# A change to a kernel

A Trainium2 kernel in Tile. Each change is traced through the code before it is run; then its result is given, and at the end why.

## The inputs

From the reference program:

~~~python
kernel_name = 'mk_adj_preln_d2_adj_512_32636e'
def setup_inputs(seed: int = 0):
    np.random.seed(seed)
    _w = jnp.asarray
    def _rec_inputs():
        import jax
        import jax.numpy as jnp
        _gk = jax.random.key(seed)
        x = 7.22e-05 + 1 * jax.random.normal(jax.random.fold_in(_gk, 1), (64, 256, 512), jnp.float32)
        _w = (1.0 + jnp.arange(256, dtype=jnp.float32)) ** -0.5
        _w = _w / _w.mean()
        _pij = jnp.clip(0.015625 * _w[:, None] * _w[None, :], 0.0, 1.0)
        _a = jax.random.uniform(jax.random.fold_in(_gk, 2), (256, 256)) < _pij
        _a = jnp.logical_or(_a, jnp.eye(256, dtype=bool))
        adj = _a.astype(jnp.int32)
        return x, adj
    x, adj = _rec_inputs()
    def _L0_gnn_setup():
        import jax, jax.numpy as jnp
        import numpy as np
        B, N, D = (8, 2048, 512)
        NEG_SLOPE = 0.2
        key = jax.random.key(seed)
        k1, k2, k3, k4, k5 = jax.random.split(key, 5)
        x = jax.random.normal(k1, (B, N, D), dtype=jnp.float32)
        adj = jax.random.randint(k2, (N, N), 0, 2, dtype=jnp.int32)
        adj = jnp.maximum(adj, jnp.eye(N, dtype=jnp.int32))
        W = jax.random.normal(k3, (D, D), dtype=jnp.float32) * (1.0 / np.sqrt(D))
        a_src = jax.random.normal(k4, (D,), dtype=jnp.float32) * (1.0 / np.sqrt(D))
        a_dst = jax.random.normal(k5, (D,), dtype=jnp.float32) * (1.0 / np.sqrt(D))
        return {'x': x, 'adj': adj, 'W': W, 'a_src': a_src, 'a_dst': a_dst}
    _L0_gnn_all = _L0_gnn_setup()
    _L0_gnn_in = {k: v for k, v in _L0_gnn_all.items() if k in ('W', 'a_src', 'a_dst', )}
    del _L0_gnn_all
    def _L1_gnn_setup():
        import jax, jax.numpy as jnp
        import numpy as np
        D_MODEL = 512
        NUM_HEADS = 8
        D_HEAD = D_MODEL // NUM_HEADS
        B, N = (4, 2048)
        key = jax.random.key(seed)
        ks = jax.random.split(key, 10)
        s = 1.0 / np.sqrt(D_MODEL)
        inp = {'h': jax.random.normal(ks[0], (B, N, D_MODEL), dtype=jnp.float32), 'adj': jax.random.randint(ks[1], (N, N), 0, 2, dtype=jnp.int32), 'Wq': jax.random.uniform(ks[2], (D_MODEL, D_MODEL), jnp.float32, -s, s), 'bq': jax.random.uniform(ks[3], (D_MODEL,), jnp.float32, -s, s), 'Wk': jax.random.uniform(ks[4], (D_MODEL, D_MODEL), jnp.float32, -s, s), 'bk': jax.random.uniform(ks[5], (D_MODEL,), jnp.float32, -s, s), 'Wv': jax.random.uniform(ks[6], (D_MODEL, D_MODEL), jnp.float32, -s, s), 'bv': jax.random.uniform(ks[7], (D_MODEL,), jnp.float32, -s, s), 'Wo': jax.random.uniform(ks[8], (D_MODEL, D_MODEL), jnp.float32, -s, s), 'bo': jax.random.uniform(ks[9], (D_MODEL,), jnp.float32, -s, s)}
        return inp
    _L1_gnn_all = _L1_gnn_setup()
    _L1_gnn_in = {k: v for k, v in _L1_gnn_all.items() if k in ('Wq', 'bq', 'Wk', 'bk', 'Wv', 'bv', 'Wo', 'bo', )}
    del _L1_gnn_all
    return {
        "x": x,
        "adj": adj,
        "L0_gnn_W": _L0_gnn_in["W"],
        "L0_gnn_a_src": _L0_gnn_in["a_src"],
        "L0_gnn_a_dst": _L0_gnn_in["a_dst"],
        "L1_gnn_Wq": _L1_gnn_in["Wq"],
        "L1_gnn_bq": _L1_gnn_in["bq"],
        "L1_gnn_Wk": _L1_gnn_in["Wk"],
        "L1_gnn_bk": _L1_gnn_in["bk"],
        "L1_gnn_Wv": _L1_gnn_in["Wv"],
        "L1_gnn_bv": _L1_gnn_in["bv"],
        "L1_gnn_Wo": _L1_gnn_in["Wo"],
        "L1_gnn_bo": _L1_gnn_in["bo"],
    }
~~~

## The kernel

This version passes the check below.

~~~python
from contextlib import ExitStack
from functools import partial
import concourse.bass as bass
import concourse.tile as tile
from concourse import mybir
from concourse.masks import make_identity
from concourse._compat import with_exitstack
F32 = mybir.dt.float32
I32 = mybir.dt.int32
AF = mybir.ActivationFunctionType
ALU = mybir.AluOpType
AX = mybir.AxisListType
PSUM = bass.MemoryType.PSUM
P = 128
HEADS = 8
NEG_SLOPE = 0.2
EPS = 1e-5
MASKED = -3.0e38
FLOOR = -1.0e30
GB = 1
@with_exitstack
def kernel_body(
    ctx: ExitStack,
    tc: tile.TileContext,
    x: bass.AP,
    adj: bass.AP,
    w: bass.AP,
    a_src: bass.AP,
    a_dst: bass.AP,
    wqT: bass.AP,
    bq: bass.AP,
    wkT: bass.AP,
    bk: bass.AP,
    wvT: bass.AP,
    bv: bass.AP,
    woT: bass.AP,
    bo: bass.AP,
    out: bass.AP,
):
    nc = tc.nc
    B, N, D = x.shape
    NC = N // P
    DC = D // P
    NT = GB * NC
    TOK = NT * P
    G = B // GB
    DH = D // HEADS
    SCALE = 1.0 / DH**0.5
    assert D == 512 and N == 256 and B % GB == 0 and DH == 64
    const = ctx.enter_context(tc.tile_pool(name="const", bufs=1))
    dram = ctx.enter_context(tc.tile_pool(name="dram", bufs=1, space=bass.MemoryType.DRAM))
    x_rows = x.rearrange("b n d -> (b n) d")
    out_rows = out.rearrange("b n d -> (b n) d")
    def load_w(src, name):
        t = const.tile([P, DC, D], F32, tag=name, name=name)
        nc.sync.dma_start(t, src.rearrange("(c p) e -> p c e", p=P))
        return t
    def load_row(src, name):
        t = const.tile([P, D], F32, tag=name, name=name)
        nc.gpsimd.dma_start(t, bass.AP(tensor=src.tensor, offset=src.offset, ap=[[0, P], [1, D]]))
        return t
    def load_col(src, name):
        t = const.tile([P, DC], F32, tag=name, name=name)
        nc.gpsimd.dma_start(t, src.rearrange("(c p) -> p c", p=P))
        return t
    ident = const.tile([P, P], F32, tag="ident", name="ident")
    make_identity(nc, ident)
    ones = const.tile([P, P], F32, tag="ones", name="ones")
    nc.gpsimd.memset(ones, 1.0)
    minus_half = const.tile([P, NT], F32, tag="minus_half", name="minus_half")
    nc.gpsimd.memset(minus_half, -0.5)
    w_sb = load_w(w, "w_sb")
    a_src_c = load_col(a_src, "a_src_c")
    a_dst_c = load_col(a_dst, "a_dst_c")
    adj_sb = const.tile([P, NC, N], I32, tag="adj_sb", name="adj_sb")
    nc.gpsimd.dma_start(adj_sb, adj.rearrange("(c p) m -> p c m", p=P))
    wq_sb = load_w(wqT, "wq_sb")
    wk_sb = load_w(wkT, "wk_sb")
    wv_sb = load_w(wvT, "wv_sb")
    wo_sb = load_w(woT, "wo_sb")
    bq_c = load_col(bq, "bq_c")
    bk_c = load_col(bk, "bk_c")
    bv_c = load_col(bv, "bv_c")
    bo_b = load_row(bo, "bo_b")
    bqs_c = const.tile([P, DC], F32, tag="bqs_c", name="bqs_c")
    nc.vector.tensor_scalar_mul(bqs_c, bq_c, SCALE)
    def norm_stats(xt, nm, small):
        mv = small.tile([P, NT, 2], F32, tag="mv", name=f"mv{nm}")
        for t in range(NT):
            st = small.tile([P, 6], F32, tag="st", name=f"st{nm}_{t}")
            nc.vector.bn_stats(st, xt[:, t, :])
            nc.vector.bn_aggr(mv[:, t, :], st)
        ve = small.tile([P, NT], F32, tag="ve", name=f"ve{nm}")
        nc.vector.tensor_scalar_add(ve, mv[:, :, 1], EPS)
        rstd = small.tile([P, NT], F32, tag="rstd", name=f"rstd{nm}")
        nc.gpsimd.tensor_tensor(rstd, ve, minus_half, op=ALU.pow)
        return mv, rstd
    def project_rows(dst, hT, w_t, t):
        for c in range(DC):
            nc.tensor.matmul(
                dst, hT[:, c, t * P : (t + 1) * P], w_t[:, c, :], start=(c == 0), stop=(c == DC - 1)
            )
    def project_T(dst, hT, w_t, e):
        for c in range(DC):
            nc.tensor.matmul(
                dst, w_t[:, c, e * P : (e + 1) * P], hT[:, c, :], start=(c == 0), stop=(c == DC - 1)
            )
    flag = const.tile([1, 1], I32, tag="flag", name="flag")
    def bounded():
        big = ctx_b.enter_context(tc.tile_pool(name="big", bufs=2))
        work = ctx_b.enter_context(tc.tile_pool(name="work", bufs=2))
        small = ctx_b.enter_context(tc.tile_pool(name="small", bufs=3))
        ps_mm = ctx_b.enter_context(tc.tile_pool(name="ps_mm", bufs=4, space=PSUM))
        ps_sc = ctx_b.enter_context(tc.tile_pool(name="ps_sc", bufs=2, space=PSUM))
        ps_av = ctx_b.enter_context(tc.tile_pool(name="ps_av", bufs=1, space=PSUM))
        def bank(shape, name):
            return ps_mm.tile(shape, F32, tag="mm", name=name)
        xts, qkv = {}, {}
        late = []
        def load_group(g):
            xt = big.tile([P, NT, D], F32, tag="x", name=f"x_{g}", bufs=6)
            src = x_rows[g * TOK : (g + 1) * TOK, :].rearrange("(t p) d -> p t d", p=P)
            for t in range(0, NT, 2):
                nc.sync.dma_start(xt[:, t : t + 2, :], src[:, t : t + 2, :])
            xts[g] = xt
        load_group(0)
        wT = work.tile([P, DC, D], F32, tag="wT", name="wT", bufs=1)
        for e in range(DC):
            pt = bank([P, D], f"pwT_{e}")
            for c in range(DC):
                nc.tensor.transpose(
                    pt[:, c * P : (c + 1) * P], w_sb[:, c, e * P : (e + 1) * P], ident
                )
            (nc.scalar.copy if e % 2 else nc.vector.tensor_copy)(wT[:, e, :], pt)
        wa = {}
        for nm, col in (("src", a_src_c), ("dst", a_dst_c)):
            pa = bank([P, D], f"pwa_{nm}")
            for e in range(DC):
                nc.tensor.matmul(
                    pa,
                    col[:, e : e + 1].to_broadcast([P, P]),
                    wT[:, e, :],
                    start=(e == 0),
                    stop=(e == DC - 1),
                )
            wa[nm] = const.tile([P, D], F32, tag=f"wa_{nm}", name=f"wa_{nm}")
            nc.vector.tensor_copy(wa[nm], pa)
        adj_f = work.tile([P, NC, N], F32, tag="eb", name="adj_f")
        nc.vector.tensor_scalar(adj_f, adj_sb, 0.0, None, op0=ALU.not_equal)
        maskT = const.tile([P, NC, N], F32, tag="maskT", name="maskT")
        pm = bank([P, NC, N], "pmask")
        for m in range(NC):
            for c in range(NC):
                nc.tensor.transpose(
                    pm[:, m, c * P : (c + 1) * P], adj_f[:, c, m * P : (m + 1) * P], ident
                )
        nc.scalar.copy(maskT, pm)
        def constants():
            pb = bank([P, D], "pbias")
            for c in range(DC):
                nc.tensor.matmul(
                    pb,
                    bv_c[:, c : c + 1].to_broadcast([P, P]),
                    wo_sb[:, c, :],
                    start=(c == 0),
                    stop=(c == DC - 1),
                )
            nc.vector.tensor_add(bo_b, pb, bo_b)
            yield 3.5
            ok = const.tile([P, 2 * DC + 5], F32, tag="ok", name="ok")
            diag = const.tile([P, P], F32, tag="diag", name="diag")
            nc.vector.memset(diag, 0.0)
            nc.vector.memset(diag[0:DH, 0:DH], 1.0)
            nc.vector.memset(diag[DH:P, DH:P], 1.0)
            rows = const.tile([P, 2 * DC], F32, tag="rows", name="rows")
            for j in range(2 * DC):
                w_t, e = (wq_sb, wk_sb)[j // DC], j % DC
                pg = bank([P, P], f"pgram_{j}")
                for c in range(DC):
                    wc = w_t[:, c, e * P : (e + 1) * P]
                    nc.tensor.matmul(pg, wc, wc, start=(c == 0), stop=(c == DC - 1))
                gm = work.tile([P, P], F32, tag="gram", name=f"gram_{j}")
                nc.vector.tensor_mul(gm, pg, diag)
                yield 1.0
                pg = bank([P, P], f"pgram2_{j}")
                nc.tensor.matmul(pg, gm, gm, start=True, stop=True)
                gm = work.tile([P, P], F32, tag="gram", name=f"gram2_{j}")
                nc.vector.tensor_copy(gm, pg)
                yield 0.3
                pg = bank([P, P], f"pgram4_{j}")
                nc.tensor.matmul(pg, gm, gm, start=True, stop=True)
                ab = work.tile([P, P], F32, tag="gabs", name=f"gabs_{j}", bufs=1)
                nc.scalar.activation(ab, pg, AF.Abs, accum_out=rows[:, j : j + 1])
                yield 0.3
            nc.vector.tensor_scalar(ok[:, 0 : 2 * DC], rows, 0.66, None, op0=ALU.is_le)
            junk = work.tile([P, D], F32, tag="junk", name="junk_b")
            sq = const.tile([P, 4], F32, tag="sq", name="sq")
            nc.vector.memset(sq, 0.0)
            for j, nm in enumerate(("src", "dst")):
                nc.vector.scalar_tensor_tensor(
                    junk, wa[nm], 1.0, wa[nm], op0=ALU.mult, op1=ALU.mult, accum_out=sq[:, j : j + 1]
                )
            for j, src in enumerate((bq, bk)):
                row = work.tile([1, D], F32, tag="brow", name=f"brow_{j}", bufs=1)
                nc.gpsimd.dma_start(row, src.rearrange("(o e) -> o e", o=1))
                nc.vector.scalar_tensor_tensor(
                    junk[0:1, :], row, 1.0, row, op0=ALU.mult, op1=ALU.mult,
                    accum_out=sq[0:1, 2 + j : 3 + j],
                )
            nc.vector.tensor_scalar(ok[:, 2 * DC : 2 * DC + 2], sq[:, 0:2], 1.95, None, op0=ALU.is_le)
            nc.vector.tensor_scalar(ok[:, 2 * DC + 2 : 2 * DC + 4], sq[:, 2:4], 1.0, None, op0=ALU.is_le)
            big_v = const.tile([P, 1], F32, tag="big_v", name="big_v")
            sqv = work.tile([P, D], F32, tag="junk", name="junk_v")
            svs = const.tile([P, DC], F32, tag="svs", name="svs")
            for c in range(DC):
                nc.vector.scalar_tensor_tensor(
                    sqv, wv_sb[:, c, :], 1.0, wv_sb[:, c, :], op0=ALU.mult, op1=ALU.mult,
                    accum_out=svs[:, c : c + 1],
                )
            nc.vector.tensor_reduce(big_v, svs, AX.X, ALU.add)
            nc.vector.tensor_scalar(
                ok[:, 2 * DC + 4 : 2 * DC + 5], big_v, 1.0e8, None, op0=ALU.is_le
            )
            okm = const.tile([P, 1], F32, tag="okm", name="okm")
            nc.vector.tensor_reduce(okm, ok, AX.X, ALU.min)
            yield 0.0
            pk = bank([1, 1], "pok")
            nc.tensor.matmul(pk, okm, ones[:, 0:1], start=True, stop=True)
            nc.vector.tensor_scalar(flag, pk, P - 0.5, None, op0=ALU.is_lt)
            yield 0.2
        def layer0(g):
            if g + 1 < G:
                load_group(g + 1)
            xt = xts[g]
            mv, rstd = norm_stats(xt, f"0_{g}", small)
            nmr = small.tile([P, NT], F32, tag="nmr", name=f"nmr_{g}")
            nc.vector.scalar_tensor_tensor(
                nmr, mv[:, :, 0], -1.0, rstd, op0=ALU.mult, op1=ALU.mult
            )
            yield 0.0
            h = big.tile([P, NT, D], F32, tag="h", name=f"h_{g}", bufs=2)
            es = small.tile([P, NT], F32, tag="es", name=f"es_{g}")
            ed = small.tile([P, NT], F32, tag="ed", name=f"ed_{g}")
            for t in range(NT):
                nc.scalar.activation(
                    h[:, t, :], xt[:, t, :], AF.Relu, bias=nmr[:, t : t + 1], scale=rstd[:, t : t + 1]
                )
                for dst, a in ((es, "src"), (ed, "dst")):
                    junk = work.tile([P, D], F32, tag="junk", name=f"junk_{g}_{t}")
                    nc.vector.scalar_tensor_tensor(
                        junk, h[:, t, :], 1.0, wa[a], op0=ALU.mult, op1=ALU.mult,
                        accum_out=dst[:, t : t + 1],
                    )
                if t % 2:
                    yield 0.0
            pe = bank([P, TOK], f"pe_{g}")
            for t in range(NT):
                nc.tensor.transpose(
                    pe[:, t * P : (t + 1) * P], es[:, t : t + 1].to_broadcast([P, P]), ident
                )
            xs = work.tile([P, 2, TOK], F32, tag="xs", name=f"xs_{g}")
            xd = small.tile([P, 2, NT], F32, tag="xd", name=f"xd_{g}")
            for j, slope in enumerate((1.0, NEG_SLOPE)):
                nc.scalar.activation(xd[:, j, :], ed, AF.Exp, scale=slope)
                nc.scalar.activation(xs[:, j, :], pe, AF.Exp, scale=slope)
            yield 0.25
            em, esum = {}, {}
            for b in range(GB):
                cols = slice(b * N, (b + 1) * N)
                eb = work.tile([P, NC, N], F32, tag="eb", name=f"eb_{g}_{b}")
                for m in range(NC):
                    t = b * NC + m
                    e1 = work.tile([P, N], F32, tag="e1", name=f"e1_{g}_{t}")
                    nc.vector.tensor_scalar_mul(e1, xs[:, 0, cols], xd[:, 0, t : t + 1])
                    nc.vector.scalar_tensor_tensor(
                        eb[:, m, :], xs[:, 1, cols], xd[:, 1, t : t + 1], e1, op0=ALU.mult, op1=ALU.max
                    )
                em[b] = work.tile([P, NC, N], F32, tag="em", name=f"em_{g}_{b}")
                nc.gpsimd.tensor_tensor(em[b], eb, maskT, op=ALU.mult)
                esum[b] = work.tile([P, N], F32, tag="esum", name=f"esum_{g}_{b}")
                nc.gpsimd.tensor_tensor(esum[b], em[b][:, 0, :], em[b][:, 1, :], op=ALU.add)
                yield 0.0
            uT = big.tile([P, DC, TOK], F32, tag="uT", name=f"uT_{g}", bufs=1)
            rs = work.tile([P, TOK], F32, tag="rs", name=f"rs_{g}", bufs=1)
            ps = bank([P, TOK], f"ps_{g}")
            for b in range(GB):
                nc.tensor.matmul(
                    ps[:, b * N : (b + 1) * N], ones, esum[b], start=True, stop=True
                )
            nc.vector.tensor_scalar_max(rs, ps, 1e-38)
            nc.vector.reciprocal(rs, rs)
            yield 0.45
            for b in range(GB):
                for dp in range(0, DC, 2):
                    pu = bank([P, 2, N], f"pu_{g}_{b}_{dp}")
                    for d in range(2):
                        for m in range(NC):
                            nc.tensor.matmul(
                                pu[:, d, :],
                                h[:, b * NC + m, (dp + d) * P : (dp + d + 1) * P],
                                em[b][:, m, :],
                                start=(m == 0),
                                stop=(m == NC - 1),
                            )
                    nc.vector.tensor_mul(
                        uT[:, dp : dp + 2, b * N : (b + 1) * N],
                        pu,
                        rs[:, b * N : (b + 1) * N]
                        .rearrange("p (o n) -> p o n", o=1)
                        .to_broadcast([P, 2, N]),
                    )
                    yield 1.7
            for t in range(NT):
                po = bank([P, D], f"po0_{g}_{t}")
                project_rows(po, uT, w_sb, t)
                nc.vector.tensor_add(xt[:, t, :], po, xt[:, t, :])
                yield 3.43
        def projections(g):
            xt = xts[g]
            mv, rstd = norm_stats(xt, f"1_{g}", small)
            yield 0.0
            hT = big.tile([P, DC, TOK], F32, tag="hT", name=f"hT_{g}", bufs=1)
            for t in range(NT):
                xn = work.tile([P, D], F32, tag="xn", name=f"xn_{g}_{t}")
                nc.vector.tensor_scalar(
                    xn, xt[:, t, :], mv[:, t, 0:1], rstd[:, t : t + 1],
                    op0=ALU.subtract, op1=ALU.mult,
                )
                yield 0.0
                pt = bank([P, DC, P], f"pt_{g}_{t}")
                for c in range(DC):
                    nc.tensor.transpose(pt[:, c, :], xn[:, c * P : (c + 1) * P], ident)
                nc.scalar.activation(hT[:, :, t * P : (t + 1) * P], pt, AF.Relu)
                nc.gpsimd.tensor_tensor(xt[:, t, :], xt[:, t, :], bo_b, op=ALU.add)
                yield 0.44
            qT = big.tile([P, DC, TOK], F32, tag="qT", name=f"qT_{g}")
            kT = big.tile([P, DC, TOK], F32, tag="kT", name=f"kT_{g}")
            v = big.tile([P, NT, D], F32, tag="v", name=f"v_{g}")
            qkv[g] = qT, kT, v
            for e in range(DC):
                pq = bank([P, TOK], f"pq_{g}_{e}")
                project_T(pq, hT, wq_sb, e)
                nc.scalar.activation(
                    qT[:, e, :], pq, AF.Identity, bias=bqs_c[:, e : e + 1], scale=SCALE
                )
                yield 1.72
                pk = bank([P, TOK], f"pk_{g}_{e}")
                project_T(pk, hT, wk_sb, e)
                nc.vector.tensor_scalar_add(kT[:, e, :], pk, bk_c[:, e : e + 1])
                yield 1.72
            for t in range(NT):
                pv = bank([P, D], f"pv_{g}_{t}")
                project_rows(pv, hT, wv_sb, t)
                nc.scalar.copy(v[:, t, :], pv)
                yield 3.43
        def attention(g):
            xt = xts.pop(g)
            qT, kT, v = qkv.pop(g)
            probs, banks, aTs = {}, {}, {}
            units = [(b, e) for b in range(GB) for e in range(DC)]
            def scores(b, e):
                ex = work.tile([P, 2, NC, N], F32, tag="ex", name=f"ex_{g}_{b}_{e}")
                psc = [
                    ps_sc.tile([P, NC, N], F32, tag="sc", name=f"psc_{g}_{b}_{e}_{r}")
                    for r in range(2)
                ]
                for m in range(NC):
                    for r in range(2):
                        rows = slice(r * DH, (r + 1) * DH)
                        nc.tensor.matmul(
                            psc[r][:, m, :],
                            kT[rows, e, b * N + m * P : b * N + (m + 1) * P],
                            qT[rows, e, b * N : (b + 1) * N],
                            start=True,
                            stop=True,
                        )
                for r in range(2):
                    nc.scalar.activation(ex[:, r, :, :], psc[r], AF.Exp)
                pm = work.tile([P, 2, NC, N], F32, tag="pm", name=f"pm_{g}_{b}_{e}")
                for r in range(2):
                    nc.vector.tensor_mul(pm[:, r, :, :], ex[:, r, :, :], maskT)
                sm = work.tile([P, 2, N], F32, tag="sm", name=f"sm_{g}_{b}_{e}")
                nc.gpsimd.tensor_tensor(sm, pm[:, :, 0, :], pm[:, :, 1, :], op=ALU.add)
                probs[b, e] = pm, sm
            def values(b, e):
                pm, sm = probs.pop((b, e))
                i = e % 2
                if i == 0:
                    banks[b] = [
                        ps_av.tile([P, 2, N], F32, tag=tag, name=f"{tag}_{g}_{b}_{e}")
                        for tag in ("pav", "psm")
                    ]
                pav, psm = banks[b]
                for m in range(NC):
                    for r in range(2):
                        h = 2 * e + r
                        nc.tensor.matmul(
                            pav[r * DH : (r + 1) * DH, i, :],
                            v[:, b * NC + m, h * DH : (h + 1) * DH],
                            pm[:, r, m, :],
                            start=(m == 0),
                            stop=(m == NC - 1),
                        )
                for r in range(2):
                    nc.tensor.matmul(
                        psm[r * DH : (r + 1) * DH, i, :],
                        ones[:, 0:DH],
                        sm[:, r, :],
                        start=True,
                        stop=True,
                    )
                if i == 0:
                    return
                if e == 1:
                    aTs[b] = work.tile([P, DC, N], F32, tag="aT", name=f"aT_{g}_{b}")
                rc = work.tile([P, 2, N], F32, tag="rc", name=f"rc_{g}_{b}_{e}")
                nc.vector.reciprocal(rc, psm)
                nc.vector.tensor_mul(aTs[b][:, e - 1 : e + 1, :], pav, rc)
            def finish(t):
                b, c = divmod(t, NC)
                po = bank([P, D], f"po1_{g}_{t}")
                project_rows(po, aTs[b], wo_sb, c)
                nc.vector.tensor_add(xt[:, t, :], po, xt[:, t, :])
                row = (g * NT + t) * P
                nc.sync.dma_start(out_rows[row : row + P, :], xt[:, t, :])
            for n, unit in enumerate(units):
                scores(*unit)
                yield 0.9
                if late:
                    late.pop(0)()
                    yield 1.3 if n == 0 else 3.43
                if n:
                    values(*units[n - 1])
                    yield 1.3
            late.append(partial(values, *units[-1]))
            late.extend(partial(finish, t) for t in range(NT))
        stages = [
            [layer0, 11.5, 0.0],
            [projections, 21.5, 1.1],
            [attention, 15.7, 2.2],
        ]
        state = [dict(g=0, gen=None, done=0.0) for _ in stages]
        side = constants()
        while any(s["g"] < G for s in state):
            keys = []
            for k, s in enumerate(state):
                if s["g"] < G and (k == 0 or state[k - 1]["g"] > s["g"]):
                    keys.append((s["g"] + s["done"] / stages[k][1] + stages[k][2], k))
            _, k = min(keys)
            s = state[k]
            if s["gen"] is None:
                s["gen"], s["done"] = stages[k][0](s["g"]), 0.0
            cost = next(s["gen"], None)
            if cost is None:
                s["g"], s["gen"], s["done"] = s["g"] + 1, None, 0.0
            else:
                s["done"] += cost
            if k == 0 and side is not None and state[0]["g"] > 0:
                if next(side, None) is None:
                    side = None
        assert side is None
        for do in late:
            do()
    def general():
        big = ctx_g.enter_context(tc.tile_pool(name="gbig", bufs=1))
        work = ctx_g.enter_context(tc.tile_pool(name="gwork", bufs=2))
        small = ctx_g.enter_context(tc.tile_pool(name="gsmall", bufs=2))
        ps_mm = ctx_g.enter_context(tc.tile_pool(name="gps_mm", bufs=2, space=PSUM))
        ps_tr = ctx_g.enter_context(tc.tile_pool(name="gps_tr", bufs=2, space=PSUM))
        ps_sc = ctx_g.enter_context(tc.tile_pool(name="gps_sc", bufs=2, space=PSUM))
        a_src_b = big.tile([P, D], F32, tag="a_src_b", name="a_src_b")
        a_dst_b = big.tile([P, D], F32, tag="a_dst_b", name="a_dst_b")
        for t, src in ((a_src_b, a_src), (a_dst_b, a_dst)):
            nc.gpsimd.dma_start(
                t, bass.AP(tensor=src.tensor, offset=src.offset, ap=[[0, P], [1, D]])
            )
        mbias = big.tile([P, NC, N], F32, tag="mbias", name="mbias")
        nc.vector.tensor_scalar(mbias, adj_sb, 0.0, MASKED, op0=ALU.is_equal, op1=ALU.mult)
        def normed_T(xt, nm):
            mv, rstd = norm_stats(xt, nm, small)
            hT = big.tile([P, DC, TOK], F32, tag="ghT", name=f"ghT{nm}")
            for t in range(NT):
                xn = work.tile([P, D], F32, tag="gxn", name=f"gxn{nm}_{t}")
                nc.vector.tensor_scalar(
                    xn, xt[:, t, :], mv[:, t, 0:1], rstd[:, t : t + 1],
                    op0=ALU.subtract, op1=ALU.mult,
                )
                pt = ps_tr.tile([P, DC, P], F32, tag="gtr", name=f"gpt{nm}_{t}")
                for c in range(DC):
                    nc.tensor.transpose(pt[:, c, :], xn[:, c * P : (c + 1) * P], ident)
                nc.scalar.activation(hT[:, :, t * P : (t + 1) * P], pt, AF.Relu)
            return hT
        def numerators(z, nm, floor):
            nmx = small.tile([P, 1], F32, tag="gnmx", name=f"gnmx{nm}")
            nc.vector.tensor_reduce(nmx, z, AX.X, ALU.max)
            nc.vector.tensor_scalar(nmx, nmx, FLOOR, -1.0, op0=ALU.max, op1=ALU.mult)
            pr = work.tile([P, N], F32, tag="gpr", name=f"gpr{nm}")
            sm = small.tile([P, 1], F32, tag="gsm", name=f"gsm{nm}")
            nc.scalar.activation(pr, z, AF.Exp, bias=nmx, accum_out=sm)
            if floor:
                nc.vector.tensor_scalar_max(sm, sm, floor)
            rc = small.tile([P, 1], F32, tag="grc", name=f"grc{nm}")
            nc.vector.reciprocal(rc, sm)
            pp = ps_tr.tile([P, NC, P], F32, tag="gtr", name=f"gpp{nm}")
            for m in range(NC):
                nc.tensor.transpose(pp[:, m, :], pr[:, m * P : (m + 1) * P], ident)
            pT = work.tile([P, NC, P], F32, tag="gpT", name=f"gpT{nm}")
            nc.vector.tensor_copy(pT, pp)
            return pT, rc
        with tc.For_i(0, G * TOK, TOK) as at:
            xt = big.tile([P, NT, D], F32, tag="gx", name="gx")
            nc.sync.dma_start(
                xt, x_rows[bass.ds(at, TOK), :].rearrange("(t p) d -> p t d", p=P)
            )
            hT = normed_T(xt, "0")
            wh = big.tile([P, NT, D], F32, tag="gwh", name="gwh")
            es = small.tile([P, NT], F32, tag="ges", name="ges")
            ed = small.tile([P, NT], F32, tag="ged", name="ged")
            for t in range(NT):
                pw = ps_mm.tile([P, D], F32, tag="gmm", name=f"gpw_{t}")
                project_rows(pw, hT, w_sb, t)
                nc.scalar.copy(wh[:, t, :], pw)
                for dst, a in ((ed, a_dst_b), (es, a_src_b)):
                    junk = work.tile([P, D], F32, tag="gjunk", name=f"gjunk_{t}")
                    nc.vector.scalar_tensor_tensor(
                        junk, wh[:, t, :], 1.0, a, op0=ALU.mult, op1=ALU.mult,
                        accum_out=dst[:, t : t + 1],
                    )
            for b in range(GB):
                per = ps_tr.tile([P, N], F32, tag="gtr", name=f"gper_{b}")
                for c in range(NC):
                    t = b * NC + c
                    nc.tensor.transpose(
                        per[:, c * P : (c + 1) * P], ed[:, t : t + 1].to_broadcast([P, P]), ident
                    )
                for c in range(NC):
                    t = b * NC + c
                    z = work.tile([P, N], F32, tag="gz", name=f"gz_{t}")
                    nc.vector.scalar_tensor_tensor(
                        z, per, es[:, t : t + 1], mbias[:, c, :], op0=ALU.add, op1=ALU.add
                    )
                    nc.vector.scalar_tensor_tensor(z, z, NEG_SLOPE, z, op0=ALU.mult, op1=ALU.max)
                    pT, rc = numerators(z, f"0_{t}", 1e-30)
                    po = ps_mm.tile([P, D], F32, tag="gmm", name=f"gpo0_{t}")
                    for m in range(NC):
                        nc.tensor.matmul(
                            po, pT[:, m, :], wh[:, b * NC + m, :], start=(m == 0), stop=(m == NC - 1)
                        )
                    nc.vector.scalar_tensor_tensor(
                        xt[:, t, :], po, rc, xt[:, t, :], op0=ALU.mult, op1=ALU.add
                    )
            hT = normed_T(xt, "1")
            qT = big.tile([P, DC, TOK], F32, tag="gqT", name="gqT")
            kT = big.tile([P, DC, TOK], F32, tag="gkT", name="gkT")
            v = big.tile([P, NT, D], F32, tag="gv", name="gv")
            for e in range(DC):
                pq = ps_mm.tile([P, TOK], F32, tag="gmm", name=f"gpq_{e}")
                project_T(pq, hT, wq_sb, e)
                nc.scalar.activation(
                    qT[:, e, :], pq, AF.Identity, bias=bqs_c[:, e : e + 1], scale=SCALE
                )
                pk = ps_mm.tile([P, TOK], F32, tag="gmm", name=f"gpk_{e}")
                project_T(pk, hT, wk_sb, e)
                nc.vector.tensor_scalar_add(kT[:, e, :], pk, bk_c[:, e : e + 1])
            for t in range(NT):
                pv = ps_mm.tile([P, D], F32, tag="gmm", name=f"gpv_{t}")
                project_rows(pv, hT, wv_sb, t)
                nc.scalar.copy(v[:, t, :], pv)
            for t in range(NT):
                b, c = divmod(t, NC)
                nc.vector.tensor_add(xt[:, t, :], xt[:, t, :], bo_b)
                av = work.tile([P, D], F32, tag="gav", name=f"gav_{t}")
                for h in range(HEADS):
                    e, r = divmod(h, 2)
                    rows = slice(r * DH, (r + 1) * DH)
                    psc = ps_sc.tile([P, N], F32, tag="gsc", name=f"gpsc_{t}_{h}")
                    nc.tensor.matmul(
                        psc,
                        qT[rows, e, t * P : (t + 1) * P],
                        kT[rows, e, b * N : (b + 1) * N],
                        start=True,
                        stop=True,
                    )
                    z = work.tile([P, N], F32, tag="gz", name=f"gz1_{t}_{h}")
                    nc.vector.tensor_add(z, psc, mbias[:, c, :])
                    pT, rc = numerators(z, f"1_{t}_{h}", None)
                    pav = ps_sc.tile([P, DH], F32, tag="gav", name=f"gpav_{t}_{h}")
                    for m in range(NC):
                        nc.tensor.matmul(
                            pav,
                            pT[:, m, :],
                            v[:, b * NC + m, h * DH : (h + 1) * DH],
                            start=(m == 0),
                            stop=(m == NC - 1),
                        )
                    nc.vector.tensor_scalar_mul(av[:, h * DH : (h + 1) * DH], pav, rc)
                pa = ps_tr.tile([P, DC, P], F32, tag="gtr", name=f"gpa_{t}")
                for c in range(DC):
                    nc.tensor.transpose(pa[:, c, :], av[:, c * P : (c + 1) * P], ident)
                aT = work.tile([P, DC, P], F32, tag="gaT", name=f"gaT_{t}")
                nc.scalar.copy(aT, pa)
                po = ps_mm.tile([P, D], F32, tag="gmm", name=f"gpo1_{t}")
                project_rows(po, aT, wo_sb, 0)
                nc.vector.tensor_add(xt[:, t, :], po, xt[:, t, :])
            nc.sync.dma_start(
                out_rows[bass.ds(at, TOK), :].rearrange("(t p) d -> p t d", p=P), xt
            )
    with ExitStack() as ctx_b:
        with tc.manual_schedule(engines={mybir.EngineType.PE}):
            bounded()
    flag_dram = dram.tile([1, 1], I32, tag="flag_dram", name="flag_dram")
    nc.sync.dma_start(flag_dram, flag)
    unproven = nc.values_load(flag_dram[0:1, 0:1], min_val=0, max_val=1)
    with tc.If(unproven > 0):
        with ExitStack() as ctx_g:
            general()
_INS = [
    "x", "adj", "L0_gnn_W", "L0_gnn_a_src", "L0_gnn_a_dst", "L1_gnn_Wq", "L1_gnn_bq", "L1_gnn_Wk",
    "L1_gnn_bk", "L1_gnn_Wv", "L1_gnn_bv", "L1_gnn_Wo", "L1_gnn_bo",
]
_TRANSPOSED = {"L1_gnn_Wq", "L1_gnn_Wk", "L1_gnn_Wv", "L1_gnn_Wo"}
def kernel(**inputs):
    import numpy as _np
    import concourse.bacc as _bacc
    import concourse.tile as _tile
    from concourse import mybir as _mybir
    from concourse.bass_utils import run_bass_kernel_spmd as _run
    nc = _bacc.Bacc("TRN2", target_bir_lowering=False, num_devices=1)
    arrays, args = {}, []
    for name in _INS:
        a = _np.asarray(inputs[name])
        a = _np.ascontiguousarray(a.T if name in _TRANSPOSED else a)
        arrays[f"in_{name}_dram"] = a
        args.append(nc.dram_tensor(f"in_{name}_dram", a.shape, _mybir.dt.from_np(a.dtype), kind="ExternalInput").ap())
    shape = _np.asarray(inputs["x"]).shape
    args.append(nc.dram_tensor("out_0_dram", shape, _mybir.dt.float32, kind="ExternalOutput").ap())
    with _tile.TileContext(nc) as tc:
        kernel_body(tc, *args)
    r = _run(nc, [arrays], core_ids=[0])
    return r.results[0]["out_0_dram"]
~~~

## The check

Each version is built for the chip and then run in the instruction-level simulator with its race detector on. The run must end, and the outputs must be finite and agree with the reference within bounds. A version can fail by a data race, a semaphore race, a deadlock, NaN or inf, wrong values, a read of memory that it has not written, or a refusal by the build. The simulator fills memory that was never written with NaN and refuses most reads of bytes that still belong to an earlier tile. Tile gives a tile its slot at its first write; tiles of one tag take their slots in the order in which the code first writes them, while other ready work may be reordered; a deadlock over slots is found when the kernel is built.

## Change 1, to the kernel above

~~~diff
--- before.py
+++ after.py
@@ -18,6 +18,7 @@
 MASKED = -3.0e38
 FLOOR = -1.0e30
 GB = 1
+Q = 32
 @with_exitstack
 def kernel_body(
     ctx: ExitStack,
@@ -67,6 +68,10 @@
     make_identity(nc, ident)
     ones = const.tile([P, P], F32, tag="ones", name="ones")
     nc.gpsimd.memset(ones, 1.0)
+    half = const.tile([P, 2, Q], F32, tag="half", name="half")
+    nc.gpsimd.memset(half, 0.0)
+    for r in range(2):
+        nc.gpsimd.memset(half[:, r, r * (Q // 2) : (r + 1) * (Q // 2)], 1.0)
     minus_half = const.tile([P, NT], F32, tag="minus_half", name="minus_half")
     nc.gpsimd.memset(minus_half, -0.5)
     w_sb = load_w(w, "w_sb")
@@ -112,26 +117,26 @@
         small = ctx_b.enter_context(tc.tile_pool(name="small", bufs=3))
         ps_mm = ctx_b.enter_context(tc.tile_pool(name="ps_mm", bufs=4, space=PSUM))
         ps_sc = ctx_b.enter_context(tc.tile_pool(name="ps_sc", bufs=2, space=PSUM))
-        ps_av = ctx_b.enter_context(tc.tile_pool(name="ps_av", bufs=1, space=PSUM))
+        ps_av = ctx_b.enter_context(tc.tile_pool(name="ps_av", bufs=2, space=PSUM))
         def bank(shape, name):
             return ps_mm.tile(shape, F32, tag="mm", name=name)
         xts, qkv = {}, {}
         late = []
         def load_group(g):
-            xt = big.tile([P, NT, D], F32, tag="x", name=f"x_{g}", bufs=6)
+            xt = big.tile([P, NT, D], F32, tag="x", name=f"x_{g}", bufs=7)
             src = x_rows[g * TOK : (g + 1) * TOK, :].rearrange("(t p) d -> p t d", p=P)
             for t in range(0, NT, 2):
                 nc.sync.dma_start(xt[:, t : t + 2, :], src[:, t : t + 2, :])
             xts[g] = xt
         load_group(0)
-        wT = work.tile([P, DC, D], F32, tag="wT", name="wT", bufs=1)
+        wT = [big.tile([P, 2, D], F32, tag="uT", name=f"wT_{i}") for i in range(2)]
         for e in range(DC):
             pt = bank([P, D], f"pwT_{e}")
             for c in range(DC):
                 nc.tensor.transpose(
                     pt[:, c * P : (c + 1) * P], w_sb[:, c, e * P : (e + 1) * P], ident
                 )
-            (nc.scalar.copy if e % 2 else nc.vector.tensor_copy)(wT[:, e, :], pt)
+            (nc.scalar.copy if e % 2 else nc.vector.tensor_copy)(wT[e // 2][:, e % 2, :], pt)
         wa = {}
         for nm, col in (("src", a_src_c), ("dst", a_dst_c)):
             pa = bank([P, D], f"pwa_{nm}")
@@ -139,7 +144,7 @@
                 nc.tensor.matmul(
                     pa,
                     col[:, e : e + 1].to_broadcast([P, P]),
-                    wT[:, e, :],
+                    wT[e // 2][:, e % 2, :],
                     start=(e == 0),
                     stop=(e == DC - 1),
                 )
@@ -193,7 +198,7 @@
                 nc.scalar.activation(ab, pg, AF.Abs, accum_out=rows[:, j : j + 1])
                 yield 0.3
             nc.vector.tensor_scalar(ok[:, 0 : 2 * DC], rows, 0.66, None, op0=ALU.is_le)
-            junk = work.tile([P, D], F32, tag="junk", name="junk_b")
+            junk = work.tile([P, D], F32, tag="junk", name="junk_b", bufs=1)
             sq = const.tile([P, 4], F32, tag="sq", name="sq")
             nc.vector.memset(sq, 0.0)
             for j, nm in enumerate(("src", "dst")):
@@ -210,7 +215,7 @@
             nc.vector.tensor_scalar(ok[:, 2 * DC : 2 * DC + 2], sq[:, 0:2], 1.95, None, op0=ALU.is_le)
             nc.vector.tensor_scalar(ok[:, 2 * DC + 2 : 2 * DC + 4], sq[:, 2:4], 1.0, None, op0=ALU.is_le)
             big_v = const.tile([P, 1], F32, tag="big_v", name="big_v")
-            sqv = work.tile([P, D], F32, tag="junk", name="junk_v")
+            sqv = work.tile([P, D], F32, tag="junk", name="junk_v", bufs=1)
             svs = const.tile([P, DC], F32, tag="svs", name="svs")
             for c in range(DC):
                 nc.vector.scalar_tensor_tensor(
@@ -228,7 +233,8 @@
             nc.tensor.matmul(pk, okm, ones[:, 0:1], start=True, stop=True)
             nc.vector.tensor_scalar(flag, pk, P - 0.5, None, op0=ALU.is_lt)
             yield 0.2
-        def layer0(g):
+        nodes, edges, norms = {}, {}, {}
+        def normalize0(g):
             if g + 1 < G:
                 load_group(g + 1)
             xt = xts[g]
@@ -237,8 +243,8 @@
             nc.vector.scalar_tensor_tensor(
                 nmr, mv[:, :, 0], -1.0, rstd, op0=ALU.mult, op1=ALU.mult
             )
-            yield 0.0
-            h = big.tile([P, NT, D], F32, tag="h", name=f"h_{g}", bufs=2)
+            yield 1.0
+            h = big.tile([P, NT, D], F32, tag="h", name=f"h_{g}", bufs=3)
             es = small.tile([P, NT], F32, tag="es", name=f"es_{g}")
             ed = small.tile([P, NT], F32, tag="ed", name=f"ed_{g}")
             for t in range(NT):
@@ -246,13 +252,15 @@
                     h[:, t, :], xt[:, t, :], AF.Relu, bias=nmr[:, t : t + 1], scale=rstd[:, t : t + 1]
                 )
                 for dst, a in ((es, "src"), (ed, "dst")):
-                    junk = work.tile([P, D], F32, tag="junk", name=f"junk_{g}_{t}")
+                    junk = work.tile([P, D], F32, tag="junk", name=f"junk_{g}_{t}", bufs=1)
                     nc.vector.scalar_tensor_tensor(
                         junk, h[:, t, :], 1.0, wa[a], op0=ALU.mult, op1=ALU.mult,
                         accum_out=dst[:, t : t + 1],
                     )
-                if t % 2:
-                    yield 0.0
+                yield 1.0
+            nodes[g] = h, es, ed
+        def weights0(g):
+            h, es, ed = nodes[g]
             pe = bank([P, TOK], f"pe_{g}")
             for t in range(NT):
                 nc.tensor.transpose(
@@ -263,7 +271,7 @@
             for j, slope in enumerate((1.0, NEG_SLOPE)):
                 nc.scalar.activation(xd[:, j, :], ed, AF.Exp, scale=slope)
                 nc.scalar.activation(xs[:, j, :], pe, AF.Exp, scale=slope)
-            yield 0.25
+            yield 1.0
             em, esum = {}, {}
             for b in range(GB):
                 cols = slice(b * N, (b + 1) * N)
@@ -275,21 +283,17 @@
                     nc.vector.scalar_tensor_tensor(
                         eb[:, m, :], xs[:, 1, cols], xd[:, 1, t : t + 1], e1, op0=ALU.mult, op1=ALU.max
                     )
-                em[b] = work.tile([P, NC, N], F32, tag="em", name=f"em_{g}_{b}")
+                em[b] = work.tile([P, NC, N], F32, tag="em", name=f"em_{g}_{b}", bufs=3)
                 nc.gpsimd.tensor_tensor(em[b], eb, maskT, op=ALU.mult)
-                esum[b] = work.tile([P, N], F32, tag="esum", name=f"esum_{g}_{b}")
+                esum[b] = work.tile([P, N], F32, tag="esum", name=f"esum_{g}_{b}", bufs=3)
                 nc.gpsimd.tensor_tensor(esum[b], em[b][:, 0, :], em[b][:, 1, :], op=ALU.add)
-                yield 0.0
-            uT = big.tile([P, DC, TOK], F32, tag="uT", name=f"uT_{g}", bufs=1)
-            rs = work.tile([P, TOK], F32, tag="rs", name=f"rs_{g}", bufs=1)
-            ps = bank([P, TOK], f"ps_{g}")
-            for b in range(GB):
-                nc.tensor.matmul(
-                    ps[:, b * N : (b + 1) * N], ones, esum[b], start=True, stop=True
-                )
-            nc.vector.tensor_scalar_max(rs, ps, 1e-38)
-            nc.vector.reciprocal(rs, rs)
-            yield 0.45
+                yield 1.0
+            edges[g] = em, esum
+        def aggregate0(g):
+            xt = xts[g]
+            h = nodes.pop(g)[0]
+            em, esum = edges.pop(g)
+            uT = big.tile([P, DC, TOK], F32, tag="uT", name=f"uT_{g}")
             for b in range(GB):
                 for dp in range(0, DC, 2):
                     pu = bank([P, 2, N], f"pu_{g}_{b}_{dp}")
@@ -302,36 +306,49 @@
                                 start=(m == 0),
                                 stop=(m == NC - 1),
                             )
-                    nc.vector.tensor_mul(
-                        uT[:, dp : dp + 2, b * N : (b + 1) * N],
-                        pu,
-                        rs[:, b * N : (b + 1) * N]
-                        .rearrange("p (o n) -> p o n", o=1)
-                        .to_broadcast([P, 2, N]),
-                    )
-                    yield 1.7
+                    nc.scalar.copy(uT[:, dp : dp + 2, b * N : (b + 1) * N], pu)
+                    yield 1.72
+            rs = small.tile([P, NT], F32, tag="rs", name=f"rs_{g}")
+            ps = bank([P, NT], f"ps_{g}")
+            for t in range(NT):
+                b, c = divmod(t, NC)
+                nc.tensor.matmul(
+                    ps[:, t : t + 1],
+                    esum[b][:, c * P : (c + 1) * P],
+                    ones[:, 0:1],
+                    start=True,
+                    stop=True,
+                )
+            nc.vector.tensor_scalar_max(rs, ps, 1e-38)
+            nc.vector.reciprocal(rs, rs)
+            yield 0.45
             for t in range(NT):
                 po = bank([P, D], f"po0_{g}_{t}")
                 project_rows(po, uT, w_sb, t)
-                nc.vector.tensor_add(xt[:, t, :], po, xt[:, t, :])
+                nc.vector.scalar_tensor_tensor(
+                    xt[:, t, :], po, rs[:, t : t + 1], xt[:, t, :], op0=ALU.mult, op1=ALU.add
+                )
                 yield 3.43
-        def projections(g):
+        def normalize1(g):
             xt = xts[g]
             mv, rstd = norm_stats(xt, f"1_{g}", small)
-            yield 0.0
-            hT = big.tile([P, DC, TOK], F32, tag="hT", name=f"hT_{g}", bufs=1)
-            for t in range(NT):
-                xn = work.tile([P, D], F32, tag="xn", name=f"xn_{g}_{t}")
+            yield 1.0
+            norms[g] = big.tile([P, NT, D], F32, tag="xn", name=f"xn_{g}")
+            for t in range(NT):
                 nc.vector.tensor_scalar(
-                    xn, xt[:, t, :], mv[:, t, 0:1], rstd[:, t : t + 1],
+                    norms[g][:, t, :], xt[:, t, :], mv[:, t, 0:1], rstd[:, t : t + 1],
                     op0=ALU.subtract, op1=ALU.mult,
                 )
-                yield 0.0
+                nc.gpsimd.tensor_tensor(xt[:, t, :], xt[:, t, :], bo_b, op=ALU.add)
+            yield 1.0
+        def projections(g):
+            xn = norms.pop(g)
+            hT = big.tile([P, DC, TOK], F32, tag="hT", name=f"hT_{g}")
+            for t in range(NT):
                 pt = bank([P, DC, P], f"pt_{g}_{t}")
                 for c in range(DC):
-                    nc.tensor.transpose(pt[:, c, :], xn[:, c * P : (c + 1) * P], ident)
+                    nc.tensor.transpose(pt[:, c, :], xn[:, t, c * P : (c + 1) * P], ident)
                 nc.scalar.activation(hT[:, :, t * P : (t + 1) * P], pt, AF.Relu)
-                nc.gpsimd.tensor_tensor(xt[:, t, :], xt[:, t, :], bo_b, op=ALU.add)
                 yield 0.44
             qT = big.tile([P, DC, TOK], F32, tag="qT", name=f"qT_{g}")
             kT = big.tile([P, DC, TOK], F32, tag="kT", name=f"kT_{g}")
@@ -379,18 +396,15 @@
                 pm = work.tile([P, 2, NC, N], F32, tag="pm", name=f"pm_{g}_{b}_{e}")
                 for r in range(2):
                     nc.vector.tensor_mul(pm[:, r, :, :], ex[:, r, :, :], maskT)
-                sm = work.tile([P, 2, N], F32, tag="sm", name=f"sm_{g}_{b}_{e}")
+                sm = work.tile([P, 2, N], F32, tag="sm", name=f"sm_{g}_{b}_{e}", bufs=6)
                 nc.gpsimd.tensor_tensor(sm, pm[:, :, 0, :], pm[:, :, 1, :], op=ALU.add)
                 probs[b, e] = pm, sm
             def values(b, e):
-                pm, sm = probs.pop((b, e))
+                pm, sm = probs[b, e]
                 i = e % 2
                 if i == 0:
-                    banks[b] = [
-                        ps_av.tile([P, 2, N], F32, tag=tag, name=f"{tag}_{g}_{b}_{e}")
-                        for tag in ("pav", "psm")
-                    ]
-                pav, psm = banks[b]
+                    banks[b, e // 2] = ps_av.tile([P, 2, N], F32, tag="pav", name=f"pav_{g}_{b}_{e}")
+                pav = banks[b, e // 2]
                 for m in range(NC):
                     for r in range(2):
                         h = 2 * e + r
@@ -401,21 +415,39 @@
                             start=(m == 0),
                             stop=(m == NC - 1),
                         )
+            def sums(b):
+                psm = bank([P, N], f"psm_{g}_{b}")
                 for r in range(2):
-                    nc.tensor.matmul(
-                        psm[r * DH : (r + 1) * DH, i, :],
-                        ones[:, 0:DH],
-                        sm[:, r, :],
-                        start=True,
-                        stop=True,
-                    )
-                if i == 0:
-                    return
-                if e == 1:
-                    aTs[b] = work.tile([P, DC, N], F32, tag="aT", name=f"aT_{g}_{b}")
-                rc = work.tile([P, 2, N], F32, tag="rc", name=f"rc_{g}_{b}_{e}")
+                    for e in range(DC):
+                        nc.tensor.matmul(
+                            psm[e * Q : (e + 1) * Q, :],
+                            half[:, r, :],
+                            probs[b, e][1][:, r, :],
+                            start=(r == 0),
+                            stop=(r == 1),
+                        )
+                rc = work.tile([P, N], F32, tag="rc", name=f"rc_{g}_{b}")
                 nc.vector.reciprocal(rc, psm)
-                nc.vector.tensor_mul(aTs[b][:, e - 1 : e + 1, :], pav, rc)
+                rb = work.tile([P, DC, N], F32, tag="rb", name=f"rb_{g}_{b}", bufs=1)
+                for e in range(DC):
+                    for r in range(2):
+                        src = rc[e * Q + r * (Q // 2) : e * Q + r * (Q // 2) + 1, :]
+                        nc.sync.dma_start(
+                            rb[r * DH : (r + 1) * DH, e, :],
+                            bass.AP(
+                                tensor=src.tensor,
+                                offset=src.offset,
+                                ap=[src.ap[0], [0, DH], [1, N]],
+                            ),
+                        )
+                aTs[b] = rb
+            def scale(b):
+                rb = aTs[b]
+                aT = aTs[b] = work.tile([P, DC, N], F32, tag="aT", name=f"aT_{g}_{b}")
+                for p in range(2):
+                    nc.vector.tensor_mul(
+                        aT[:, 2 * p : 2 * p + 2, :], banks[b, p], rb[:, 2 * p : 2 * p + 2, :]
+                    )
             def finish(t):
                 b, c = divmod(t, NC)
                 po = bank([P, D], f"po1_{g}_{t}")
@@ -432,12 +464,15 @@
                 if n:
                     values(*units[n - 1])
                     yield 1.3
-            late.append(partial(values, *units[-1]))
+            late.append(lambda: (sums(0), values(*units[-1]), scale(0)))
             late.extend(partial(finish, t) for t in range(NT))
         stages = [
-            [layer0, 11.5, 0.0],
-            [projections, 21.5, 1.1],
-            [attention, 15.7, 2.2],
+            (normalize0, 1.0 + NT, 0.6, 0.0),
+            (weights0, 1.0 + GB, 0.4, 0.9),
+            (aggregate0, 10.8, 1.0, 1.6),
+            (normalize1, 2.0, 0.1, 2.75),
+            (projections, 21.5, 1.0, 3.1),
+            (attention, 14.0, 1.0, 4.2),
         ]
         state = [dict(g=0, gen=None, done=0.0) for _ in stages]
         side = constants()
@@ -445,7 +480,7 @@
             keys = []
             for k, s in enumerate(state):
                 if s["g"] < G and (k == 0 or state[k - 1]["g"] > s["g"]):
-                    keys.append((s["g"] + s["done"] / stages[k][1] + stages[k][2], k))
+                    keys.append((s["g"] + s["done"] / stages[k][1] * stages[k][2] + stages[k][3], k))
             _, k = min(keys)
             s = state[k]
             if s["gen"] is None:
@@ -455,7 +490,7 @@
                 s["g"], s["gen"], s["done"] = s["g"] + 1, None, 0.0
             else:
                 s["done"] += cost
-            if k == 0 and side is not None and state[0]["g"] > 0:
+            if k >= 2 and side is not None:
                 if next(side, None) is None:
                     side = None
         assert side is None
~~~

### Trace

1. The diff, hunk by hunk.
 - `Q = 32` and `half` [128,2,32]: a new const tile, three GpSimd memsets.
 - `ps_av` goes to bufs=2, and later only tag "pav" uses it. Tag "x" goes from 6 to 7.
 - `wT` becomes two [128,2,512] tiles in tag "uT", now with 2 slots. "junk" goes to 1.
 - `layer0` splits into `normalize0`, `weights0` and `aggregate0`; "h", "em" and "esum" get 3.
 - The row sums move from a broadcast `ps` [128,256] to `ps` [128,2], and `rs` now scales after the projection.
 - `normalize1` splits from `projections`; "xn" becomes [128,2,512] in `big`.
 - "sm" gets 6. `sums` fills one bank, `rc` is copied to `rb` by 8 DMAs, and `scale` writes `aT`.
 - `stages` has six rows; `constants` advances when `k >= 2`.

2. PSUM. "mm" takes 4 banks, "sc" 2 and "pav" 2, which is 8 of 8. `psm` [128,256] and `ps` [128,2] each fit one "mm" bank.

3. SBUF, in bytes per partition.
 - const: five weights 40960, ident and ones 1024, half 256, adj_sb and maskT 4096, bo_b 2048, wa 4096, diag 512, making 52992. Fourteen tiny tiles padded to 32 bytes (`ok` to 64) add 480: 53472.
 - big: x 7×4096=28672, uT 8192, h 12288, xn 8192, hT 8192, qT, kT and v 24576: 90112.
 - work: eb 4096, gram 1024, gabs 512, junk 2048, brow 2048, xs 4096, e1 2048, em 6144, esum 3072, ex 8192, pm 8192, sm 12288, rc 2048, rb 4096, aT 8192: 68096.
 - small: nine tags ×3×32 = 864.
 - The total is 212544. The Trainium skill's SBUF page gives 224−16 KiB, about 212992. It fits with a few hundred bytes left, if nothing hidden needs more. A narrow margin remains as a risk.

4. `wT` in tag "uT". Both slots hold `wT[0]` and `wT[1]`; e=0,1 go to tile 0 and e=2,3 to tile 1, and the `wa` matmuls read `wT[e // 2][:, e % 2, :]`. `uT_0` waits for those matmuls, which stand earlier in PE order.

5. Does `bo_b` get its sum before `normalize1(0)` reads it? The first step with `k >= 2` is the first step of `aggregate0(0)`, and it advances `constants` to `nc.vector.tensor_add(bo_b, pb, bo_b)`. `normalize1(0)` needs `state[2]["g"] > 0`, several steps later. The 27 steps of `constants` run out easily over 64 groups, so `assert side is None` holds.

6. Stage keys and slots. `normalize0(g)` runs at g to g+0.6, `weights0` at g+0.9 to 1.3, `aggregate0` at g+1.6 to 2.6 (costs 3.44+0.45+6.86=10.75), `normalize1` at g+2.75 to 2.85, `projections` at g+3.1 to 4.1, `attention` at g+4.2 to about 5.32 (15.66/14).
 - "h": `normalize0(g+3)` begins at g+3, after `aggregate0(g)`; 3 slots hold. "em" and "esum": `weights0(g+2)` begins at g+2.9; two are live.
 - "x": `finish(1)` of g is emitted in `attention(g+1)` after 8.73 of work, key g+5.82. `x_{g+7}` is loaded at key g+6. Seven are live.
 - "xn" and "hT": two slots suffice.

7. Can `qT_{g+2}` lock up? Its first write comes at key g+5.1+0.88/21.5=g+5.141, while `scores(3)` of g, the last reader of `qT_g`, comes at g+4.2+13.46/14=g+5.161. The ACT write waits on a later PE instruction. On PE, the matmuls of `pq` need only an "mm" bank; `scores(3)` uses "sc" banks, freed by earlier Exps. The next `projections` step is at g+5.221. At most a few other "mm" tiles fall between and they are evacuated independently, so PE reaches `scores(3)`. `v_{g+2}` is written near g+5.78, after the deferred `values` of g. No cycle.

8. `sm`, `pm` and "pav". At the first late item, `sm_0..3` of g and `sm_0` of g+1 live: 5 of 6. `pm`: `scores0` of g+1 takes the slot of `pm_2`, whose reader `values(2)` is earlier. The two "pav" banks of g are read by `scale`, emitted in step n=0 of `attention(g+1)`; the next `pav` write is at n=1. In PE order come `sums`, `values(3)`, then `finish(0)`, then `values(0)`; `scale` needs only the first two plus the DMAs.

9. Accumulation bits. In `sums`, r=0 runs e=0..3 with start, each on its own quadrant 32e..32e+31; r=1 accumulates. Does one start clear another group? The Trainium skill's PSUM page makes the zero region the bank times the written quadrants, so the four groups are independent, even in one bank. M=32 fills the quadrant exactly. Column tiles at 0, 32, 64 and 96 are positions which the TensorE page lists. All have K=128, so there is one row tile. In `pav`, i=1 starts after both matmuls of i=0 are complete, and its start clears bits, not data.

10. Values of `psm`. `half[:, 0, :]` is one in columns 0..15 and `half[:, 1, :]` in 16..31. So partitions 32e+0..15 hold head 2e's sums and 32e+16..31 head 2e+1's; the other r adds zero. All 128 partitions are written before `nc.vector.reciprocal(rc, psm)`.

11. The `rb` DMAs. The source is partition 32e+16r, for example 112 at e=3, r=1, with `ap=[src.ap[0], [0, DH], [1, N]]`: one partition, 64 repeats, 256 elements. The destination is `rb[64r:64r+64, e, :]`, 16384 elements on each side. The zero step stays inside the partition, and the DMA page permits a repeating source. Shapes [1,64,256] and [64,256] differ by a unit dimension; the element counts agree, and whether the builder minds is not printed. Eight DMAs cover r=0,1 and e=0..3, thus all of `rb` before `scale` reads it. The AP keeps `src.tensor`, so the dependency on `rc` is visible. `rb` has one slot, and the next group's DMAs wait for `scale`.

12. `scale`: p=0 covers e=0,1 and p=1 covers e=2,3, matching `banks[b, e // 2]`. Row 64r+d of chunk e is head 2e+r, which matches `rb`. One input is in PSUM and one in SBUF, legal on VectorE. `lambda` evaluates its tuple in order, and `aTs[b]` is `aT` before `finish` reads it.

13. `aggregate0`: `esum` columns as stationary and `ones[:, 0:1]` moving give the sum over m for node n on partition n. `uT` is unnormalized; multiplying row n of `po` by `rs[:, t]` after the linear projection gives the same result. Two single-column groups with start write disjoint columns and never accumulate. The operands of `scalar_tensor_tensor` are PSUM, an SBUF scalar and SBUF.

14. `normalize1` writes `norms[g][:, t, :]` from `xt` before GpSimd adds `bo_b` to the same t; `projections` transposes `xn[:, t, ...]` afterwards. "junk" with one slot is written only by VectorE and never read; `junk_b` and `junk_v` have no yield inside their use.

15. Weighing. No ordering, value or slot fault was found. The riskiest new access is the repeated-partition copy into `rb`, closed by `ap=[src.ap[0], [0, DH], [1, N]]` with eight full writes before `scale`. What remains is the narrow SBUF margin and the unit dimension in that DMA, both build matters. The forecast is a pass.

Verdict before the run: it passes the check (chance of passing: 77 in 100).

### Result

The version passed the check. It also gave the right result on a Trainium2 chip.

## Why change 1 passed

A near version read memory that it had not written, or went out of bounds:

~~~text
RuntimeError: Attempt to read data for psum tensor pav_0_0_2_882 (id: 84) accessed memory that's partially uninitialized
~~~

From that version to this one:

~~~diff
--- before.py
+++ after.py
@@ -441,4 +441,7 @@
                             ),
                         )
+                aTs[b] = rb
+            def scale(b):
+                rb = aTs[b]
                 aT = aTs[b] = work.tile([P, DC, N], F32, tag="aT", name=f"aT_{g}_{b}")
                 for p in range(2):
@@ -462,5 +465,5 @@
                     values(*units[n - 1])
                     yield 1.3
-            late.append(lambda: (sums(0), values(*units[-1])))
+            late.append(lambda: (sums(0), values(*units[-1]), scale(0)))
             late.extend(partial(finish, t) for t in range(NT))
         stages = [
~~~

The version could most easily have broken at the deferred item that opens the next group. Bank `pav_0_0_2` holds units e=2 and e=3. In `values`, `i = e % 2`, so unit 2 writes `pav[..., 0, :]` and unit 3 writes `pav[..., 1, :]`. Unit 3 is `units[-1]`, whose `values` call is deferred.

The line that keeps this right is `late.append(lambda: (sums(0), values(*units[-1]), scale(0)))`. The tuple is evaluated in order, so the matmuls of unit 3 are written in the program before `scale` reads `banks[b, 1]`, and Tile records a true read-after-write.

In the near version the lines of `scale` stood inside `sums`, which was called before `values(*units[-1])`. Its `tensor_mul` with p=1 reads both halves of `pav_0_0_2` while only index 0 has been written. The message names exactly that tensor as "partially uninitialized".

The deciding rule comes from the code and the message: a read depends only on writes that the code has already issued. The simulator's check for reads of memory not yet written then exposes the missing half in the first group. What later groups would read there on a chip was not run.

The trace in hindsight. Step 12 decided it, with step 8: "`lambda` evaluates its tuple in order", and in PE order "`sums`, `values(3)`", before `scale`. Neither states that unit 3 fills the second half of `banks[b, 1]`, and step 15 ranks the copy into `rb` as riskiest, while the near run failed at the bank read.

The recount gives 212544 of about 212,800 bytes, a few hundred left; 27 yields in `constants`; 15.66 for an attention group; and keys 5.141, 5.161 and 5.221.

The pass settles that the build takes the space and the [1,64,256] against [64,256] copy, and that step 7's early `qT` write does not lock up; that step leaned on "at most a few other "mm" tiles", an estimate not counted.

To carry over. When work is moved between deferred callables, list for each PSUM bank which unit writes which half, and check that every writer is issued in the code before the reader of the whole bank.
